# A change to a kernel

A Trainium2 kernel in raw Bass. Each change is traced through the code before it is run; then its result is given, and at the end why.

## The inputs

From the reference program:

~~~python
kernel_name = 'mk_metaformer_d2_conv_nhwc512_r4_d45907'
~~~

The reference program's inputs, by name, type and shape:

~~~text
x: float32 [8, 24, 24, 128]
L0_conv_wq_w: float32 [16, 128]
L0_conv_wq_b: float32 [16]
L0_conv_wk_w: float32 [16, 128]
L0_conv_wk_b: float32 [16]
L0_conv_wv_w: float32 [16, 128]
L0_conv_wv_b: float32 [16]
L0_conv_out_w: float32 [128, 16]
L0_conv_out_b: float32 [128]
L0_conv_w_bias_table: float32 [24, 24]
L0_ffn_router: float32 [128, 8]
L0_ffn_shared_gate: float32 [128, 64]
L0_ffn_shared_up: float32 [128, 64]
L0_ffn_shared_down: float32 [64, 128]
L0_ffn_W_gate: float32 [8, 128, 64]
L0_ffn_W_up: float32 [8, 128, 64]
L0_ffn_W_down: float32 [8, 64, 128]
L1_conv_Wq: float32 [128, 16]
L1_conv_Wk: float32 [128, 16]
L1_conv_Wv: float32 [128, 128]
L1_conv_gamma: float32 [1]
L1_ffn_switch_w: float32 [16, 128]
L1_ffn_switch_b: float32 [16]
L1_ffn_expert_w: float32 [16, 128, 128]
L1_ffn_expert_b: float32 [16, 128]
~~~

## The kernel

This version passes the check below. Parts that the changes do not touch are left out, as marked.

~~~python
from contextlib import ExitStack
import concourse.bass as bass
from concourse import mybir
F32 = mybir.dt.float32
F32R = mybir.dt.float32r
BF16 = mybir.dt.bfloat16
I32 = mybir.dt.int32
ALU = mybir.AluOpType
ACT = mybir.ActivationFunctionType
AX = mybir.AxisListType
B, S, C = 8, 24, 128
SS = S * S
N = B * SS
P = 128
NT = N // P
# ... lines 16 to 24 left out
GT = 9
# ... lines 26 to 28 left out
EPS_C, EPS_T = 1e-6, 1e-5
K_ID, K_TRI, K_ONE, K_DIAG, K_SEL, K_SGN, K_PRI, K_EB = 0, 128, 256, 384, 480, 992, 994, 1026
K_N = K_EB + 16
K_COLS = K_N + NT
class Steps:
    def __init__(self, eng, sem):
        self.eng, self.sem, self.base, self.n = eng, sem, 0, 0
    def did(self, ins):
        ins.then_inc(self.sem, 1)
        self.n += 1
    def wait(self):
        self.eng.wait_ge(self.sem, self.base + self.n)
    def enter(self, i, per):
        self.start, self.per = self.base + self.n, per
        self.base, self.n = self.start + i * per, 0
    def leave(self, trips):
        assert self.n == self.per, (self.n, self.per)
        self.base, self.n = self.start + trips * self.per, 0
def metaformer_kernel(nc, A, out):
    ctx = ExitStack()
    with ctx:
# ... lines 50 to 61 left out
        R = sb("R", [P, NT, C])
# ... lines 63 to 65 left out
        NG = NT // GT
        st_all = sb("st", [P, NG, GT, 6])
        sm_all = sb("sm", [P, NG, 6, GT])
        rstd_all = sb("rstd", [P, NG, GT])
        st, sm, rstd = ([a[:, g] for g in range(NG)] for a in (st_all, sm_all, rstd_all))
# ... lines 71 to 75 left out
        psum = [ctx.enter_context(nc.psum_tensor(f"ps{j}", [P, 1024], F32)) for j in range(4)]
# ... lines 77 to 79 left out
        def norm_stats(d, src, n, p, rows, eps, var_ok, mean=0.5):
            for t in range(n):
                ins = nc.vector.bn_stats(st[p][:rows, t, :], src[:, t, :])
            norm_moments(d, ins, n, p, rows, eps, var_ok, mean)
        def norm_moments(d, ins, n, p, rows, eps, var_ok, mean=0.5):
            moments(d, ins, st[p][:rows, 0:n, :], sm[p], n, rows, eps, var_ok, mean)
        def moments(d, ins, s, m, n, rows, eps, var_ok, mean):
            d.did(ins)
# ... lines 88 to 100 left out
        NORM_STEPS = 7
        def norm_rstd(n, p, rows, rstd_ok):
            nc.gpsimd.tensor_tensor(rstd[p][:rows, :n], sm[p][:rows, 5, :n], neg_half[:rows, :n],
                                    ALU.pow).then_inc(rstd_ok, 1)
        def norm_apply(src, n, p, rows, xn_ok):
            for t in range(n):
                ins = nc.vector.tensor_scalar(xn[p][:rows, t, :], src[:, t, :], sm[p][:rows, 4, t:t + 1],
                                              rstd[p][:rows, t:t + 1], ALU.subtract, ALU.mult)
            ins.then_inc(xn_ok, 1)
# ... lines 110 to 135 left out
        xall = stage1.enter_context(nc.sbuf_tensor("xall", [G96, B * T96, C], F32))
        NB1 = B * T96
        st1 = stage1.enter_context(nc.sbuf_tensor("st1", [G96, NB1, 6], F32))
# ... lines 139 to 154 left out
        with nc.Block() as block:
            @block.sync
            def _(sp):
# ... lines 158 to 171 left out
                sp.dma_start(R[:], A["x"].rearrange("b h w c -> (b h w) c").rearrange(
# ... lines 173 to 197 left out
            def _(dve):
                d = Steps(dve, dve1)
                def variances(i):
                    for b in (2 * i, 2 * i + 1):
                        dve.wait_ge(xa_in[b], 16)
                        for t in range(T96 * b, T96 * (b + 1)):
                            ins = nc.vector.bn_stats(st1[:, t, :], xall[:, t, :])
                    d.did(ins)
# ... lines 206 to 294 left out
        ksub, eks, ekvs, eqs, tab, wmix = (sem(n) for n in "ksub eks ekvs eqs tab wmix".split())
        mix_ps, qTs, y_ok, tok_ps, tok_ok, ones2 = (sem(n) for n in "mix_ps qTs y_ok tok_ps tok_ok ones2".split())
        y_in = sems("y_in")
        TOK = (6, 7, 0, 1)
        dve2 = sem("dve2")
        kv4 = kvq[:].rearrange("p b t (x d) -> p b t x d", x=3)
        split_h = sem("split_h")
        def btd(a):
            return a[:].rearrange("p b (t d) -> p b t d", t=T96)
        def half(a, h):
            return a[:, 4 * h:4 * h + 4].rearrange("p b (t d) -> p b t d", t=T96)
        var3, rs3, dve3, nm3 = (sem(n) for n in "var3 rs3 dve3 nm3".split())
        xn3 = sems("xn3")
        nmr3 = [lsb(f"nmr3_{g}", [P, GT]) for g in range(2)]
        with nc.Block() as block:
            @block.vector
            def _(dve):
                d = Steps(dve, dve2)
                f = Steps(dve, dve3)
                def stats3(n):
                    dve.wait_ge(tok_ok, n + 1)
                    for t in range(3 * n, 3 * n + 3):
                        ins = nc.vector.bn_stats(st[t // GT][:, t % GT, :], R[:, t, :])
                    if n % 3 == 2:
                        norm_moments(f, ins, GT, n // 3, P, EPS_T, var3, mean=-0.5 if n < 6 else 0.5)
                d.did(nc.vector.tensor_reduce(kx[:], kv4[:, :, :, 0, :].rearrange("p b t d -> p t d b"), AX.X, ALU.max))
                d.wait()
                for h in range(2):
                    nc.vector.tensor_tensor(half(ek, h), kv4[:, 4 * h:4 * h + 4, :, 0, :],
                                            kx[:].unsqueeze(1).to_broadcast([G96, 4, T96, HID]),
                                            ALU.subtract).then_inc(ksub, 1)
                dve.wait_ge(eqs, 1)
                d.did(nc.vector.tensor_scalar(eq[:], eq[:], 1.0, None, ALU.add))
                dve.wait_ge(tab, 1)
                dve.wait_ge(ldk, 16)
                nc.vector.tensor_tensor(Wmix[:].rearrange("p (k i) -> p k i", k=4),
                                        konst[:G96, K_DIAG:K_DIAG + G96].rearrange("p (k i) -> p k i", k=4),
                                        tabT[:].unsqueeze(1).to_broadcast([G96, 4, S]), ALU.mult).then_inc(wmix, 1)
                for h in range(2):
                    dve.wait_ge(eks, h + 1)
                    nc.vector.tensor_tensor(half(ekv, h), half(ek, h), kv4[:, 4 * h:4 * h + 4, :, 1, :],
                                            ALU.mult).then_inc(ekvs, 1)
                for h in range(2):
                    m = mt[:, 2 * h:2 * h + 2]
                    dve.wait_ge(qTs, h + 1)
                    d.did(nc.vector.tensor_tensor(m[:, 1], bank[3 * h][:TD, :CH], m[:, 0], ALU.mult))
                    d.wait()
                    d.did(nc.vector.reciprocal(m[:, 0], m[:, 1]))
                    d.wait()
                    nc.vector.tensor_tensor(y[h][:], bank[3 * h + 1][:TD, :CH], m[:, 0], ALU.mult).then_inc(y_ok, 1)
                dve.wait_ge(split_h, 1)
                dve.wait_ge(ldr, 16)
                nc.vector.tensor_tensor(gu_w[1][:], wstage[:], gu_w[0][:].bitcast(F32), ALU.subtract)
                for i in range(2):
                    for j in range(NT // 6):
                        n = NT // 6 * i + j
                        dve.wait_ge(tok_ps, n + 1)
                        nc.vector.tensor_tensor(R[:, 3 * n:3 * n + 3, :], R[:, 3 * n:3 * n + 3, :],
                                                bank[TOK[n % len(TOK)]][:, :CH].rearrange("p (t c) -> p t c", c=C),
# ... lines 354 to 360 stand in the diff
                nc.scalar.activation(tabT[:], tabT[:], ACT.Exp).then_inc(tab, 1)
                nc.scalar.activation(btd(eq), kv4[:, :, :, 2, :], ACT.Exp, scale=-1.0).then_inc(eqs, 1)
                for h in range(2):
                    act.wait_ge(ksub, h + 1)
                    nc.scalar.activation(ek[:, 4 * h:4 * h + 4], ek[:, 4 * h:4 * h + 4], ACT.Exp).then_inc(eks, 1)
                for h in range(2):
                    act.wait_ge(mix_ps, h + 1)
                    nc.scalar.activation(mt[:, 2 * h], bank[3 * h + 2][:TD, :CH], ACT.Copy).then_inc(qTs, 1)
                act.wait_ge(ones2, 1)
                for h in range(2):
                    act.wait_ge(y_ok, h + 1)
                    for t in range(1, T96, 2):
                        to = ytok[0:HID, :].rearrange("d (b t n) -> d b t n", b=B, t=T96)
                        act.dma_start(to[:, 4 * h:4 * h + 4, t, :],
                                      y[h][t * HID:(t + 1) * HID, :].rearrange("d (b n) -> d b n", b=4)
                                      ).then_inc(y_in[h], 16)
                    if h == 0:
                        act.wait_ge(lds, 16)
                        nc.scalar.activation(gu_w[0][:], wstage[:], ACT.Copy).then_inc(split_h, 1)
                for g in range(2):
                    act.wait_ge(nm3, g + 1)
                    for t in range(GT):
                        ins = nc.scalar.activation(xn[g][:, t, :], R[:, GT * g + t, :], ACT.Identity,
                                                   bias=nmr3[g][:, t:t + 1], scale=rstd[g][:, t:t + 1])
                        if t % 3 == 2:
                            ins.then_inc(xn3[g], 1)
# ... lines 387 to 393 stand in the diff
                        pool.wait_ge(rs3, g + 1)
                        nc.gpsimd.tensor_tensor(nmr3[g][:], sm[g][:, 4, :], rstd[g][:], ALU.mult).then_inc(nm3, 1)
            @block.sync
            def _(sp):
                sp.dma_start(wd[:, 0:NB2 - 1, :], A["wd"].rearrange("(k p) c -> p k c", p=P)).then_inc(ld2, 16)
                sp.dma_start(wd[0:H2, NB2 - 1, :], A["wd_s"]).then_inc(ld2, 16)
                sp.dma_start(rt2[:], A["rt2"]).then_inc(ld2, 16)
                sp.wait_ge(ones2, 1)
                for h in range(2):
                    sp.wait_ge(y_ok, h + 1)
                    for t in range(0, T96, 2):
                        to = ytok[0:HID, :].rearrange("d (b t n) -> d b t n", b=B, t=T96)
                        sp.dma_start(to[:, 4 * h:4 * h + 4, t, :],
                                     y[h][t * HID:(t + 1) * HID, :].rearrange("d (b n) -> d b n", b=4)
                                     ).then_inc(y_in[h], 16)
                sp.dma_start(rt1[:], A["rt1"]).then_inc(ld2, 16)
                sp.dma_start(rb1[:], A["rb1"].rearrange("(o e) -> o e", o=1).to_broadcast([P, E1])).then_inc(ld2, 16)
                sp.dma_start(gam[:], A["gam"].rearrange("(o e) -> o e", o=1).to_broadcast([P, 1])).then_inc(ld2, 16)
                sp.dma_start(ew[:], A["ew"]).then_inc(ld2, 16)
                sp.dma_start(eb[:], A["eb"].rearrange("(o e) c -> o e c", o=1).to_broadcast([P, E1, C])).then_inc(ld2, 16)
                sp.dma_start(ebr[:], A["eb"]).then_inc(ld2, 16)
                sp.wait_ge(ld2, 16 * LOADS2)
            @block.tensor
            def _(pe):
                pe.wait_ge(wmix, 1)
                pe.wait_ge(dve2, 2)
                for h in range(2):
                    pe.wait_ge(ekvs, h + 1)
                    for b in range(4):
                        at = slice(b * G96, (b + 1) * G96)
                        nc.tensor.matmul(bank[3 * h][:TD, at], ek[:, 4 * h + b], Wmix[:], start=True, stop=True)
                        nc.tensor.matmul(bank[3 * h + 1][:TD, at], ekv[:, 4 * h + b], Wmix[:], start=True, stop=True)
                        last = nc.tensor.transpose(bank[3 * h + 2][:TD, at], eq[:, 4 * h + b], ident[:G96, :G96])
                    last.then_inc(mix_ps, 1)
                pe.wait_ge(ldo, 32)
                for h in range(2):
                    pe.wait_ge(y_in[h], 16 * T96)
                    for j in range(NT // 6):
                        n = NT // 6 * h + j
                        if n >= len(TOK):
                            pe.wait_ge(tok_ok, n - len(TOK) + 1)
                        for t in range(3):
                            last = nc.tensor.matmul(bank[TOK[n % len(TOK)]][:, t * P:(t + 1) * P],
                                                    ytok[:, (3 * n + t) * P:(3 * n + t + 1) * P], wo[:],
                                                    start=True, stop=True)
                        last.then_inc(tok_ps, 1)
        local.close()
        TRIPS3 = NG // 2
        BEFORE = 2
        var5, rs5, xn5, dve5, k0 = (late_sem(n) for n in "var5 rs5 xn5 dve5 k0".split())
        V = [sb(f"V{p}", [P, NB_SS, C + 1]) for p in range(2)]
        Q = [sb(f"Q{p}", [97, NB_SS * P], F32R) for p in range(3)]
        K = [sb(f"K{p}", [97, NB_SS * P], F32R) for p in range(3)]
        carry = sb("carry", [P, 2, E1])
        lg2 = sb("lg2", [P, NT, E2])
        mx = [sb(f"mx{p}", [P, NB_SS - 1 + P]) for p in range(2)]
        pt_tiles = [wide0[:, p * NB_SS * NB_SS * P:(p + 1) * NB_SS * NB_SS * P].rearrange("j (k i) -> j k i", k=NB_SS)
                    for p in range(2)]
        nomax = sb("nomax", [33, SS])
        sH = [sb(f"sH{p}", [P, SS], F32R) for p in range(2)]
# ... lines 454 to 462 left out
        tr3, xt3, xl3 = (sem(n) for n in "tr3 xt3 xl3".split())
        dve3b, ex3, spl3, cps3, cH3, sl3 = (
            sem(n) for n in "dve3b ex3 spl3 cps3 cH3 sl3".split())
        wz3 = late_sem("wz3")
        cs, cin, cin0 = late_sems("cs", 3), late_sems("cin"), late_sem("cin_first")
        cT = lsb("cT", [E2, N])
        CB = [0, 1, 4, 5, 6, 7]
        TB = 4
        TH = NT // 2
        EARLY = TH // TB
        d8, ex8 = ([a[:, h * TH:(h + 1) * TH] for h in range(2)] for a in (
            lsb("d8", [P, NT, E2]), lsb("ex8", [P, NT, E2])))
        weights = lsb("weights", [P, NT, E2])
        w8 = [lsb(f"w8_{k}", [P, TH, E2]) for k in range(3)]
        col = [lsb(f"col{k}", [P, TH]) for k in range(2)]
        def wide(c):
            return c[:].unsqueeze(2).to_broadcast([P, TH, E2])
        def first_max(d, v, oh, tmp, m):
            pri = konst[:, K_PRI:K_PRI + E2].unsqueeze(1).to_broadcast([P, TH, E2])
            d.did(nc.vector.tensor_tensor(tmp[:], v, wide(m), ALU.is_equal))
            d.wait()
            d.did(nc.vector.tensor_tensor(tmp[:], tmp[:], pri, ALU.mult))
            d.wait()
            d.did(nc.vector.tensor_reduce(m[:], tmp[:], AX.X, ALU.max))
            d.wait()
            d.did(nc.vector.tensor_tensor(oh[:], tmp[:], wide(m), ALU.is_equal))
            d.wait()
        def choose(d, h):
            lg = lg2[:, h * TH:(h + 1) * TH, :]
            d.did(nc.vector.tensor_reduce(col[0][:], lg, AX.X, ALU.max))
            d.wait()
            nc.vector.tensor_tensor(d8[h], lg, wide(col[0]), ALU.subtract).then_inc(sl3, 1)
            first_max(d, lg, w8[0], w8[2], col[0])
            d.eng.wait_ge(sl3, h + 1)
            d.did(nc.vector.scalar_tensor_tensor(lg, w8[0][:], -1.0e30, d8[h], ALU.mult, ALU.add))
            d.wait()
            d.did(nc.vector.tensor_reduce(col[1][:], lg, AX.X, ALU.max))
            d.wait()
            first_max(d, lg, w8[1], w8[2], col[1])
            d.did(nc.vector.tensor_tensor(w8[0][:], w8[0][:], w8[1][:], ALU.add))
        def weigh(d, h):
            d.eng.wait_ge(ex3, h + 1)
            d.did(nc.vector.tensor_reduce(col[0][:], ex8[h], AX.X, ALU.add))
            d.wait()
            d.did(nc.vector.reciprocal(col[1][:], col[0][:]))
            d.did(nc.vector.tensor_tensor(w8[1][:], w8[0][:], ex8[h], ALU.mult))
            d.wait()
            nc.vector.tensor_tensor(weights[:, h * TH:(h + 1) * TH], w8[1][:], wide(col[1]),
                                    ALU.mult).then_inc(spl3, 1)
        cB = [pt_tiles[0][:, 0:E2 // 2, 0:CH], pt_tiles[1][:, 0:E2 // 2, P:P + CH]]
        def spread(sp, c, first=0, done=None):
            at = slice(CH * c, CH * (c + 1))
            by_half = combine_w[:, at].rearrange("(k two) n -> two k n", two=2)
            end = E2 // 2 if done is None else first + 1
            for half in range(2):
                sp.dma_start(cB[c % 2][H2 * half:H2 * (half + 1), first:end],
                             by_half[half:half + 1, first:end].to_broadcast([H2, end - first, CH])
                             ).then_inc(cin[c % 2] if done is None else done, 16)
        WB = (0, 4, 5, 6) + (4,) * (NT // TB - EARLY)
        def store_weights(sp, first, end, done):
# ... lines 523 to 530 stand in the diff
                dve.wait_ge(tr3, 3 * (g - 1))
                for t in range(GT):
                    ins = nc.vector.tensor_scalar(xn[g % 2][:, t, :], R[:, GT * g + t, :], sm[g][:, 4, t:t + 1],
                                                  rstd[g][:, t:t + 1], ALU.subtract, ALU.mult)
                    if t % 3 == 2:
                        ins.then_inc(xn3[g % 2], 1)
            def low_halves3(g):
                for u in range(3 * g, 3 * g + 3):
                    dve.wait_ge(xt3, u + 1)
                    at = slice(CH * u, CH * (u + 1))
                    nc.vector.tensor_tensor(xTL[:, at], bank[CB[u % 6]][:, :CH], xTH[:, at].bitcast(F32),
                                            ALU.subtract).then_inc(xl3, 1)
            def keep_logits(g):
                u = 3 * g + 2
                dve.wait_ge(lm3[u % 2], u // 2 + 1)
# ... lines 546 to 551 stand in the diff
            keep_logits(0)
            apply(3)
            keep_logits(1)
            dve.wait_ge(lg3[1], 1)
            d = Steps(dve, dve3b)
            choose(d, 0)
            weigh(d, 0)
            for g in range(2, NG):
                low_halves3(g)
                keep_logits(g)
            dve.wait_ge(lg3[1], 2)
            choose(d, 1)
            return d
        def weights_copy(act, b):
            act.wait_ge(cps3, b + 1)
            nc.scalar.activation(cT[:, b * TB * P:(b + 1) * TB * P], bank[WB[b]][:E2, :], ACT.Copy).then_inc(cH3, 1)
        def router_scalar(act):
            for i in range(TRIPS3):
                for u in range(6):
                    q, n = u % 2, 3 * i + u // 2
                    if (i, u) == (1, 2):
                        act.wait_ge(sl3, 1)
                        nc.scalar.activation(ex8[0], d8[0], ACT.Exp).then_inc(ex3, 1)
                    act.wait_ge(tr3, 6 * i + u + 1)
                    if n:
                        act.wait_ge(lm3[q], n)
                    nc.scalar.activation(xTf[q][:], bank[CB[u]][:, :CH], ACT.Copy)
                    nc.scalar.activation(xTH[:, slice(CH * (6 * i + u), CH * (6 * i + u + 1))], bank[CB[u]][:, :CH],
                                         ACT.Copy).then_inc(xt3, 1)
                    if (i, u) == (1, 4):
                        weights_copy(act, 0)
            for b in range(1, EARLY):
                weights_copy(act, b)
            act.wait_ge(sl3, 2)
            nc.scalar.activation(ex8[1], d8[1], ACT.Exp).then_inc(ex3, 1)
            nc.scalar.activation(once[0:1, 0:1], konst[0:1, K_ID:K_ID + 1], ACT.Silu)
        def weights_transposed(b):
            for t in range(TB):
                last = nc.tensor.transpose(bank[WB[b]][:E2, t * P:(t + 1) * P], weights[:, b * TB + t, :], ident)
            last.then_inc(cps3, 1)
        def router_tensor(pe):
            def logits(i, u):
                q = u % 2
                pe.wait_ge(xt3, 6 * i + u + 1)
                if u % 3 == 0 and i:
                    pe.wait_ge(lg3[u // 3], i)
                for t in range(3):
                    k = 3 * (u % 3) + t
                    last = nc.tensor.matmul(bank[2 + u // 3][:, k * E2:(k + 1) * E2], xTf[q][:, t * P:(t + 1) * P],
                                            rt2[:], start=True, stop=True)
                last.then_inc(lm3[q], 1)
            for i in range(TRIPS3):
                for u in range(6):
                    pe.wait_ge(xn3[u // 3], 3 * i + u % 3 + 1)
                    if i:
                        pe.wait_ge(xl3, u + 1)
                    for t in range(3):
                        last = nc.tensor.transpose(bank[CB[u]][:, t * P:(t + 1) * P],
                                                   xn[u // 3][:, 3 * (u % 3) + t, :], ident)
# ... lines 611 to 619 left out
            for b in range(1, EARLY):
# ... lines 621 to 637 left out
        ZFILLS = SLOTS // (SR * 12) + NT // 12
# ... lines 639 to 646 left out
            return v // (NB2 - 1) * NB2 + v % (NB2 - 1)
        def rows(u):
            return H2 if shared(u) else P
        STATS_AT, RSTD_AT, NORM_AT = (20, 37), (25, 42), (28, 46)
        FIRST_T, FIRST_QK = (32, 34, 36), (38, 40, 42, 44)
        FIRST_E = ((46, 4), (47, 7), (48, 4), (50, 4), (52, 4), (52, 7), (54, 4), (56, 4), (57, 7), (58, 4))
        JB = [(k * P, min(P, SS - k * P)) for k in range(NB_SS)]
        def energy_halves(u):
            return [j for j, (at, _) in enumerate(FIRST_E) if at == u]
        def halves_in(b, u):
            return max((j + 1 for j, (at, b_) in enumerate(FIRST_E) if b_ == b and at < u), default=0)
        FILLS, QK_FILLS = 27, 15
        LATE_W = (4, 6, 8, 10, 12)
        def rows_to(sp, n):
            q = n % 3
            sp.dma_start(Q[q][0:64, :SS].bitcast(F32), sQK[n % 2][0:64, :].bitcast(F32)).then_inc(qk_in[n % 2], 16)
            sp.dma_start(K[q][0:64, :SS].bitcast(F32), sQK[n % 2][64:128, :].bitcast(F32)).then_inc(qk_in[n % 2], 16)
        def moe_gpsimd(pool):
                z = Steps(pool, k0)
                firsts = [(K[q][:], 0.0) for q in range(3)] + [(Q[q][64:97, :], 0.0) for q in range(3)]
                firsts += [(Q[q][r:r + 1, :], -1.0) for q in range(3) for r in (64, 96)]
                firsts += [(Q[q][:, SS:], 0.0) for q in range(3)]
                firsts += [(V[p][64:P, NB_SS - 1, :C], 0.0) for p in range(2)]
                firsts += [(V[p][:, :, C:C + 1], 1.0) for p in range(2)] + [(carry[:], 0.0)]
                firsts += [(mx[p][:], 0.0) for p in range(2)] + [(nomax[:], 0.0)]
                firsts += [(pt_tiles[p][64:P, NB_SS - 1, :], 0.0) for p in range(2)]
                firsts += [(pt_tiles[0][:, :, SS:], 0.0), (pt_tiles[1][:, :, :P - SS % P], 0.0)]
                for u in range(UNITS):
                    if shared(u):
                        continue
                    v, c = pair(u), u // NB2
                    if u == 0:
                        pool.wait_ge(cin0, 32)
                    else:
                        pool.wait_ge(cin[c % 2], 32 * (c // 2 + 1))
                    pool.wait_ge(s_ok, u + 1)
                    if v >= 2:
                        pool.wait_ge(h_ok, pair_unit(v - 2) + 1)
                    nc.gpsimd.tensor_tensor(t4[v % 2], cB[c % 2][:, u % NB2, :], s4[u % 2], ALU.mult).then_inc(t_ok, 1)
                    if v == 8:
                        nc.gpsimd.memset(zrow, 0.0).then_inc(z4, 1)
                    elif u in RSTD_AT:
                        g = RSTD_AT.index(u)
                        pool.wait_ge(var5, g + 1)
                        norm_rstd(GT, g, P, rs5)
                    elif v > 8 and z.n < len(firsts) and u - 1 not in RSTD_AT:
                        ap, value = firsts[z.n]
                        pool.wait_ge(t_ok, v + 1)
                        z.did(nc.gpsimd.memset(ap.bitcast(F32), value))
                        z.wait()
                assert z.n == len(firsts) == FILLS
                z.wait()
        def moe_sync(sp):
                store_weights(sp, 0, 1, cs[0])
                sp.wait_ge(cs[0], 16)
                spread(sp, 0, 0, cin0)
                spread(sp, 0, 1)
                store_weights(sp, 1, EARLY, cs[1])
                sp.wait_ge(cs[1], 16)
# ... lines 706 to 714 stand in the diff
                    sp.wait_ge(t_ok, (NB2 - 1) * (c - 1))
                    spread(sp, c)
                    if c in (CHUNKS - 3, CHUNKS - 2):
                        n = c - CHUNKS + 3
                        sp.wait_ge(k0, QK_FILLS)
                        sp.wait_ge(sth, 2 * (n + 1))
                        rows_to(sp, n)
                    for k in range(4 * (c - 4), min(4 * (c - 3), SLOTS // (SR * 12))):
                        sp.dma_start(slots[k * SR * 12:(k + 1) * SR * 12, :].rearrange("(p t) c -> p t c", t=12),
                                     zrow[:SR]).then_inc(zf4, 16)
                    if c - 8 in range(NT // 12):
                        first = SLOTS + (c - 8) * P * 12
                        sp.dma_start(slots[first:first + P * 12, :].rearrange("(p t) c -> p t c", t=12),
                                     zrow).then_inc(zf4, 16)
                sp.wait_ge(zf4, 16 * ZFILLS)
                for done in early_sems:
                    sp.sem_clear(done)
        def moe_tensor(pe):
                def product3(o, w, at):
                    nc.tensor.matmul(o, gu_w[0][:, w], xTH[:, at], start=True, stop=False)
                    nc.tensor.matmul(o, gu_w[0][:, w], xTL[:, at], start=False, stop=False)
                    return nc.tensor.matmul(o, gu_w[1][:, w], xTH[:, at], start=False, stop=True)
                def feed(u):
                    c, k = divmod(u, NB2)
                    tokens = slice(CH * c, CH * (c + 1))
                    if u >= 2:
                        pe.wait_ge(s_ok, u - 1)
                        if shared(u - 2):
                            pe.wait_ge(h_ok, u - 1)
                    product3(bank[u % 2][:, :CH], slice(2 * k * P, (2 * k + 1) * P), tokens).then_inc(g_ps, 1)
                    if not shared(u):
                        v = pair(u)
                        if v >= 2:
                            pe.wait_ge(h_ok, pair_unit(v - 2) + 1)
                        product3(bank[2 + v % 2][:, :CH], slice((2 * k + 1) * P, (2 * k + 2) * P), tokens).then_inc(u_ps, 1)
                def down(u):
                    c, k = divmod(u, NB2)
                    o, q = bank[5 + c % 2][:, :CH], u % 3
                    if k == 0 and c >= 2:
                        pe.wait_ge(yS, c - 1)
                    pe.wait_ge(h_ok, u + 1)
                    nc.tensor.matmul(o, wd[:, k, :], h4[q], start=k == 0, stop=k == NB2 - 1).then_inc(dn, 1)
                def first_transposes(c):
                    pe.wait_ge(xn5, 1)
                    if c:
                        pe.wait_ge(t_lo, c)
                    for t in range(3):
                        last = nc.tensor.transpose(bank[4][:, t * P:(t + 1) * P], xn[0][:, 3 * c + t, :], ident)
                    last.then_inc(t_ps, 1)
                def first_qk(n, h):
                    pe.wait_ge(t_lo, 3)
                    if n or h:
                        pe.wait_ge(sth, 2 * n + h)
                    w = slice(W_QK, W_QK + C)
                    o = bank[4][:, :HALF]
                    at = slice(n * SS + h * HALF, n * SS + (h + 1) * HALF)
                    nc.tensor.matmul(o, gu_w[0][:, w], hT[:, at], start=True, stop=False)
                    nc.tensor.matmul(o, gu_w[0][:, w], lT[:, at], start=False, stop=False)
                    nc.tensor.matmul(o, gu_w[1][:, w], hT[:, at], start=False, stop=True).then_inc(qkh, 1)
# ... lines 774 to 799 left out
                pe.wait_ge(wz3, 1)
                for u in range(UNITS + LAG):
# ... lines 802 to 808 left out
                    if u in LATE_W:
                        b = EARLY + LATE_W.index(u)
# ... lines 811 to 822 left out
        def moe_scalar(act):
# ... lines 824 to 838 left out
                for u in range(UNITS + LAG + 1):
                    if u + 1 < UNITS:
                        silu(u + 1)
                    if u in LATE_W:
                        weights_copy(act, EARLY + LATE_W.index(u))
# ... lines 844 to 861 left out
        def moe_vector(dve, d3):
# ... lines 863 to 873 left out
                def residual(c):
                    dve.wait_ge(zt, c + 1)
                    at = slice(3 * c, 3 * c + 3)
                    nc.vector.tensor_tensor(R[:, at, :], R[:, at, :], bank[7][:, :CH].rearrange("p (t c) -> p t c", c=C),
                                            ALU.add).then_inc(R_ok, 1)
                def stats(g, part):
                    if part == 0:
                        dve.wait_ge(R_ok, 3 * (g + 1))
                    for t in range(3 * part, 3 * part + 3):
                        ins = nc.vector.bn_stats(st[g][:, t, :], R[:, GT * g + t, :])
                    if part == 2:
                        norm_moments(f, ins, GT, g, P, EPS_C, var5)
                def normalised(g, part):
                    if part == 0:
                        dve.wait_ge(rs5, g + 1)
                    for t in range(3 * part, 3 * part + 3):
                        ins = nc.vector.tensor_scalar(xn[g][:, t, :], R[:, GT * g + t, :], sm[g][:, 4, t:t + 1],
                                                      rstd[g][:, t:t + 1], ALU.subtract, ALU.mult)
                    if part == 2:
                        ins.then_inc(xn5, 1)
# ... lines 894 to 914 left out
                f = Steps(dve, dve5)
# ... lines 916 to 944 left out
        gidx = sb("gidx", [P, NT], I32)
        prob = sb("prob", [P, NT])
# ... lines 947 to 969 left out
        ROUTED = NG - 1
# ... lines 971 to 988 left out
            return max((adds_by(i) for i in range(j) if set(step_banks(i)) & set(step_banks(j))), default=0)
        NYE = 6
        xe = [xe_all[:SR, e * CH:(e + 1) * CH].rearrange("p (t c) -> p t c", c=C) for e in range(NXE)]
        fetched = [xn[0][:], xn[1][:], wide0[:, GT * C:2 * GT * C].rearrange("p (t c) -> p t c", c=C)]
        xeT = [wide0[:, 2 * GT * C + q * CH:2 * GT * C + (q + 1) * CH] for q in range(NBANK)]
        spare = wide0[:SR, 2 * GT * C + NBANK * CH:]
        ye = [spare[:, e * CH:(e + 1) * CH].rearrange("p (t c) -> p t c", c=C) for e in range(NYE)]
        dense_w = lsb("dense_w", [P, GT, E1])
        drop_w = lsb("drop_w", [P, GT])
        wT = lsb("wT", [E1, GT * P])
        xTd = lsb("xTd", [P, GT * P])
        stT = st_all[:, 2:4].rearrange("p g t s -> p (g t) s")
        smT = [lsb("smT2", [P, 6, 13]), lsb("smT3", [P, 6, 5])]
        rstdT, nmrT = lsb("rstdT", [P, 18]), lsb("nmrT", [P, 18])
        routing = dict(lg=[*lg, lsb("lgT", [P, 13, E1]), lg[1]], lx=[*lx, lsb("lxT", [P, 13, E1]), lx[1]],
                       w1=[*w1, lsb("w1T", [P, 13, E1]), w1[1]], oh=[*oh, lsb("ohT", [P, 13, E1], BF16), oh[1]],
                       cm=[*cm, lsb("cmT", [P, 8, 13]), cm[1]])
        xnT, trT, cpT, lcT, bsT = (late_sem(n) for n in "xnT trT cpT lcT bsT".split())
        in7, st7 = late_sems("in7", E1), late_sems("st7", NYE)
        tr7, xt7, ym7, ye7 = (late_sem(n) for n in "tr7 xt7 ym7 ye7".split())
        dw9, wt9, wc9, q9, s9, b9 = (late_sem(n) for n in "dw9 wt9 wc9 q9 s9 b9".split())
        ga8 = late_sems("ga8", ROUTED * 3)
        r8, d8o, o8 = late_sem("r8"), late_sem("d8o"), late_sem("o8")
        rows_in = slots[0:SLOTS, :].rearrange("(e p t) c -> e p t c", e=E1, t=3)
        rows_out = slots[SLOTS + N:, :].rearrange("(e p t) c -> e p t c", e=E1, t=3)
        out_t = out.rearrange("b h w c -> (b h w) c").rearrange("(t p) c -> p t c", p=P)
        def halves(ap, rows=P):
            return ap[:rows].rearrange("r (h n) -> r h n", h=2)[:, :, :HALF]
        def i_blocks(n):
            g, odd = n // 2, n % 2
            if not odd:
                return [(k * P, m, GT * g + k, 0) for k, (_, m) in enumerate(JB)]
            return [(0, P // 2, GT * g + NB_SS - 1, P // 2)] + [
                ((k + 1) * P, P, GT * g + NB_SS + k, 0) for k in range(NB_SS - 1)]
        def tiles(g):
            return slice(GT * g, GT * (g + 1))
        def ahead(n):
            g, chunks = ((n + 3) // 2, (0, 1)) if n % 2 else ((n + 2) // 2, (2,))
            return (g, chunks) if 0 <= g < NG else (None, ())
        def behind(n, lag):
            g = (n - lag) // 2
            return g if (n - lag) % 2 == 0 and 0 <= g < NG else None
        def xn_buffer(g):
            return xn[g % 2] if g < NG - 1 else wide0[:, :GT * C].rearrange("p (t c) -> p t c", c=C)
        def l_bank(g, c):
            return bank[2] if (g, c) == (1, 2) else bank[4 + c % 2]
        def router_in(g, c):
            return xTf[(3 * g + c) % 2]
        def group_size(g):
            return GROUP[g][1] - GROUP[g][0]
        def route(what, g):
            a = routing[what][g]
            return a[:, :, :group_size(g)] if what == "cm" else a[:, :group_size(g), :]
        def tail_xn(t):
            return xn[0][:, t - FIRST2, :] if t < DENSE0 else wide0[:, (t - DENSE0) * C:(t - DENSE0 + 1) * C]
        def tail_xT(c):
            first, end = TAIL[c]
            return xTf[c % 2][:] if first < DENSE0 else xTd[:, (first - DENSE0) * P:(end - DENSE0) * P]
        def per_expert(c, n=GT):
            return c.unsqueeze(2).to_broadcast([P, n, E1])
# ... lines 1049 to 1055 stand in the diff
                    pool.wait_ge(var5, g + 1)
                    pool.wait_ge(xn5, g - 1)
                    norm_rstd(GT, p, P, rs5)
                    pool.wait_ge(rs5, g + 1)
                    pool.wait_ge(t_ps, 3 * (g - 1))
                    for t in range(GT):
                        ins = nc.gpsimd.tensor_scalar(xn[p][:, t, :], R[:, GT * g + t, :], sm[p][:, 4, t:t + 1],
                                                      rstd[p][:, t:t + 1], ALU.subtract, ALU.mult)
                    ins.then_inc(xn5, 1)
                def scatter(g, ts):
                    if ts[0] == 0:
                        pool.wait_ge(sx6, g + 1)
                    for t in ts:
                        nc.gpsimd.indirect_dma_start(
                            slots, bass.IndirectOffsetOnAxis(sidx[g % 2][:, t:t + 1], 0),
                            xn_buffer(g)[:, t, :], None).then_inc(sc6[g % 2], 16)
                def rstd6(g):
                    p = g % 2
                    pool.wait_ge(var6, g + 1)
                    norm_rstd(GT, p, P, rs6)
                    pool.wait_ge(rs6, 2 * g + 1)
                    nc.gpsimd.tensor_tensor(nmr[p][:], sm[p][:, 4, :], rstd[p][:], ALU.mult).then_inc(rs6, 1)
                def rstd_tail(g):
                    n, at = group_size(g), slice(GROUP[g][0] - FIRST2, GROUP[g][1] - FIRST2)
                    pool.wait_ge(var6, g + 1)
                    nc.gpsimd.tensor_tensor(rstdT[:, at], smT[g - 2][:, 5, :], neg_half[:, :n], ALU.pow).then_inc(rs6, 1)
                    pool.wait_ge(rs6, 2 * g + 1)
                    nc.gpsimd.tensor_tensor(nmrT[:, at], smT[g - 2][:, 4, :], rstdT[:, at], ALU.mult).then_inc(rs6, 1)
                pool.wait_ge(zf4, 16 * ZFILLS)
                rstd6(0)
                rstd6(1)
                scatter(0, range(GT))
                rstd_tail(2)
                scatter(1, range(0, SPLIT))
                rstd_tail(3)
                scatter(1, range(SPLIT, GT))
                scatter(2, range(GT))
                pool.wait_ge(pv, NB_SS * B)
                for j in range(NYE):
                    pool.wait_ge(st7[j], 16 * len(range(j, E1, NYE)))
                for t in range(GT * ROUTED):
                    nc.gpsimd.indirect_dma_start(
                        fetched[t // GT][:, t % GT, :], None, slots,
                        bass.IndirectOffsetOnAxis(gidx[:, t:t + 1], 0)).then_inc(ga8[t // 3], 16)
            @block.sync
            def _(sp):
                moe_sync(sp)
                sp.wait_ge(k0, FILLS)
                for n in range(2, B):
                    q = n % 3
                    sp.wait_ge(st_ok, n - 1)
                    if n >= 3:
                        sp.wait_ge(et_ps, NB_SS * (n - 2))
                    rows_to(sp, n)
                    if n >= 3:
                        sp.dma_start(K[q][64:97, :SS].bitcast(F32), nomax[:]).then_inc(no_max, 16)
                sp.wait_ge(sc6[0], 16 * GT * 2)
                sp.wait_ge(sc6[1], 16 * GT)
                for e in range(E1):
                    if e >= NXE:
                        sp.wait_ge(tr7, e - NXE + 1)
                    sp.dma_start(xe[e % NXE], rows_in[e]).then_inc(in7[e], 16)
                def put_dense(first, end, done):
                    sp.wait_ge(d8o, done)
                    sp.dma_start(out_t[:, first:end, :], R[:, first:end, :]).then_inc(o8, 16)
                def put_part(part):
                    at = slice(3 * part, 3 * part + 3)
                    sp.wait_ge(r8, part + 1)
                    sp.dma_start(out_t[:, at, :], R[:, at, :]).then_inc(o8, 16)
# ... lines 1125 to 1128 left out
                put_dense(31, NT, 2)
# ... lines 1130 to 1133 left out
            def _(dve):
                d = Steps(dve, dve5)
                o_step = Steps(dve, rr5)
                r = Steps(dve, r6)
# ... lines 1138 to 1155 left out
                def attended(n, ks):
# ... lines 1157 to 1164 left out
                    for k in ks:
                        _, m, tile, lo = blocks[k]
                        o = bank[6 + k // 3][lo:lo + m, k % 3 * (C + 1):k % 3 * (C + 1) + C]
                        at = R[lo:lo + m, tile, :]
# ... lines 1169 to 1237 left out
                def place_index(g):
# ... lines 1239 to 1244 left out
                    trash = konst[:, K_N:K_N + NT][:, at]
# ... lines 1246 to 1271 left out
                d.base = BEFORE * NORM_STEPS
# ... lines 1273 to 1275 left out
                for n in range(B):
                    stats = n + 2 if n in (0, 1) else behind(n, 3)
                    for k in range(NB_SS):
# ... lines 1279 to 1284 left out
                        if stats is not None and k < 3:
# ... lines 1286 to 1291 left out
                            for t in range(3 * k, 3 * k + 3):
                                to = st[stats % 2][:, t, :] if stats < 2 or n < 2 else stT[:, t, :]
                                ins = nc.vector.bn_stats(to, R[:, GT * stats + t, :])
# ... lines 1295 to 1313 left out
                    if stats is not None and n < B - 1:
                        norm_moments(d, ins, GT, stats % 2, P, EPS_C if n in (0, 1) else EPS_T,
# ... lines 1316 to 1323 left out
                def stats_tail(first, end):
                    for t in range(first, end):
                        ins = nc.vector.bn_stats(stT[:, t - FIRST2, :], R[:, t, :])
                    return ins
                def moments_tail(g, ins):
                    first, end = GROUP[g]
                    moments(d, ins, stT[:, first - FIRST2:end - FIRST2, :], smT[g - 2], end - first, P, EPS_T, var6, -0.5)
# ... lines 1331 to 1350 left out
                def combine(part):
                    dve.wait_ge(ga8[part], 16 * 3)
                    for t in range(3 * part, 3 * part + 3):
                        ins = nc.vector.scalar_tensor_tensor(R[:, t, :], fetched[t // GT][:, t % GT, :], prob[:, t:t + 1],
                                                             R[:, t, :], ALU.mult, ALU.add)
                    ins.then_inc(r8, 1)
                count, latest = 0, {}
                def add_to(t, of, weight):
# ... lines 1359 to 1361 left out
                    at = R[:, t, :]
# ... lines 1363 to 1383 left out
                def add_expert_bias(first, end, b, done, last=True):
                    dve.wait_ge(b9, done)
                    dve.wait_ge(s9, count)
                    ins = nc.vector.tensor_tensor(R[:, first:end, :], R[:, first:end, :],
                                                  bank[b][:, :(end - first) * C].rearrange("p (t c) -> p t c", c=C), ALU.add)
                    if last:
                        ins.then_inc(d8o, 1)
# ... lines 1391 to 1422 left out
                add_expert_bias(35, NT, 5, 2)
# ... lines 1424 to 1426 left out
            def _(act):
# ... lines 1428 to 1444 left out
                for n in range(B):
                    g = behind(n, 4)
                    for k in range(NB_SS):
# ... lines 1448 to 1470 left out
                        if g is not None and k < 3:
# ... lines 1472 to 1474 left out
                            for t in range(3 * k, 3 * k + 3):
                                ins = nc.scalar.activation(xn_buffer(g)[:, t, :], R[:, GT * g + t, :], ACT.Identity,
                                                           bias=nmr[g % 2][:, t:t + 1], scale=rstd[g % 2][:, t:t + 1])
                            ins.then_inc(xn6, 1)
                        if k == 3 and 0 <= n < B:
# ... lines 1480 to 1482 left out
                            for kk, (_, m) in enumerate(JB):
                                at = kk // 4 * 512 + kk % 4 * C
                                ins = nc.scalar.activation(V[n % 2][:m, kk, :C], psum[2][:m, at:at + C], ACT.Copy,
                                                           scale=gam[:m])
                            ins.then_inc(v_ok, 1)
# ... lines 1488 to 1496 left out
                def normalise_tail(c):
                    first, end = TAIL[c]
                    for t in range(first, end):
                        i = t - FIRST2
                        ins = nc.scalar.activation(tail_xn(t), R[:, t, :], ACT.Identity, bias=nmrT[:, i:i + 1],
                                                   scale=rstdT[:, i:i + 1])
                    ins.then_inc(xnT, 1)
# ... lines 1504 to 1546 left out
            def _(pe):
# ... lines 1548 to 1798 left out
                weights_across(35, NT, 5)
# ... lines 1800 to 1802 left out
                expert_bias(35, NT, 5)
# ... lines 1804 to 1806 left out
def constants():
# ... lines 1808 to 1823 left out
    k[:, K_N:K_N + NT] = SLOTS + np.arange(NT)[None, :] * P + row[:, None]
# ... lines 1825 to 1861 left out
~~~

## The check

Each version is built for the chip and then run in the instruction-level simulator with its race detector on. The run must end, and the outputs must be finite and agree with the reference within bounds. A version can fail by a data race, a semaphore race, a deadlock, NaN or inf, wrong values, a read of memory that it has not written, or a refusal by the build. The simulator fills memory that was never written with NaN and refuses most reads of bytes that still belong to an earlier tile.

## Change 1, to the kernel above

~~~diff
--- before.py
+++ after.py
@@ -354,7 +354,6 @@
                                                 ALU.add).then_inc(tok_ok, 1)
                         if n:
                             stats3(n - 1)
-                stats3(NT // 3 - 1)
             @block.scalar
             def _(act):
                 act.wait_ge(ldt, 64)
@@ -387,7 +386,7 @@
             @block.gpsimd
             def _(pool):
                 nc.gpsimd.memset(ytok[:, :2 * SS], 1.0).then_inc(ones2, 1)
-                for g in range(NG):
+                for g in range(NG - 1):
                     pool.wait_ge(var3, g + 1)
                     norm_rstd(GT, g, P, rs3)
                     if g < 2:
@@ -523,8 +522,12 @@
             at = slice(first * TB * P, end * TB * P)
             sp.wait_ge(cH3, end)
             sp.dma_start(combine_w[:, at], cT[:, at]).then_inc(done, 16)
-        def router_gpsimd():
+        def router_gpsimd(pool):
             nc.gpsimd.memset(wd[H2:P, NB2 - 1, :], 0.0).then_inc(wz3, 1)
+            pool.wait_ge(wz3, 1)
+            pool.wait_ge(var3, NG)
+            norm_rstd(GT, NG - 1, P, rs3)
+            pool.wait_ge(rs3, NG)
         def router_vector(dve):
             def apply(g):
                 dve.wait_ge(rs3, g + 1)
@@ -546,6 +549,11 @@
                 nc.vector.tensor_copy(lg2[:, GT * g:GT * (g + 1), :],
                                       bank[2 + g % 2][:, :GT * E2].rearrange("p (t e) -> p t e", e=E2)
                                       ).then_inc(lg3[g % 2], 1)
+            f = Steps(dve, dve3)
+            f.n = (NG - 1) * NORM_STEPS
+            for t in range(GT - 3, GT):
+                ins = nc.vector.bn_stats(st[NG - 1][:, t, :], R[:, GT * (NG - 1) + t, :])
+            norm_moments(f, ins, GT, NG - 1, P, EPS_T, var3)
             low_halves3(0)
             apply(2)
             low_halves3(1)
@@ -706,9 +714,9 @@
                 spread(sp, 1)
                 sp.wait_ge(t_ok, NB2 - 1)
                 spread(sp, 2)
-                store_weights(sp, EARLY, NT // TB, cs[2])
                 sp.wait_ge(t_ok, 2 * (NB2 - 1))
                 spread(sp, 3)
+                store_weights(sp, EARLY, NT // TB, cs[2])
                 sp.wait_ge(cs[2], 16)
                 sp.wait_ge(z4, 1)
                 for c in range(4, CHUNKS):
@@ -1049,7 +1057,7 @@
         with nc.Block() as block:
             @block.gpsimd
             def _(pool):
-                router_gpsimd()
+                router_gpsimd(pool)
                 moe_gpsimd(pool)
                 for g in range(BEFORE, NG):
                     p = g % 2
~~~

### Trace

1. The diff by hunk.
- 354: removes `stats3(NT // 3 - 1)` from the token block on Vector. This covers `tok_ok`, `st[3]`, `R` tiles 33..35, `sm[3]`, `dve3`, `var3`.
- 387: the Pool loop of that block runs over `range(NG - 1)`, touching `var3`, `rs3`, `sm[3]`, `rstd[3]`.
- 523: `router_gpsimd(pool)` gains waits on `wz3`, `var3`, `rs3` and one `norm_rstd` for group 3.
- 546: `router_vector` gains three `bn_stats` and one `norm_moments`, with a `Steps` on `dve3` preset by `f.n`.
- 706: `store_weights(sp, EARLY, NT // TB, cs[2])` moves behind `spread(sp, 3)`. Touched: `combine_w`, `cT`, `cH3`, `t_ok`, `cB[1]`.
- 1049: the call now passes `pool`.

2. Indices of the moved statistics. N = 8*576 = 4608, so NT = 36 and NG = 4. The token loop runs n = 0..11, and `stats3(n - 1)` runs for 0..10. Call 9 covers tiles 27..29 and call 10 covers 30..32, filling `st[3]` entries 0..5. The removed call 11 covered tiles 33..35, entries 6..8. The new code has t in 6..8 with `R[:, GT * (NG - 1) + t, :]`, which is tiles 33..35. All nine entries of `st[3]` are written before the moments read them. The mean argument was 0.5 for n = 11, since `-0.5 if n < 6 else 0.5`, and the default is `mean=0.5`. `EPS_T` and `var3` also agree.

3. Step count of `dve3`. In the old block `norm_moments` ran at n = 2, 5, 8, 11; now it runs at 2, 5, 8. With `NORM_STEPS = 7` the semaphore stands at 21 when the block ends. The body of `moments` is partly left out, but `d.base = BEFORE * NORM_STEPS` continues a counter after two groups the same way, so 7 per group is confirmed there. The new object has base 0, n = 21. `d.did(ins)` makes it 22 and the next wait asks for 22, which only the last new `bn_stats` can reach. Too low a preset would have let waits pass early; 21 is exact.

4. The removed block held `dve.wait_ge(tok_ok, 12)`. Who now orders the n = 11 add into R tiles 33..35 before the new `bn_stats`? The add is followed by `stats3(10)`, which waits only for `tok_ok` 11 and issues three `bn_stats`. Then the block ends. The Trainium skill warns that the Vector DRAIN does not make a same-engine read-after-write safe, though one intervening Vector op removed the staleness measured there. What stands between is the end of one `nc.Block()` and the start of the next. Does that boundary wait for completion? The token block opens with a `tensor_reduce` of `kv4` on Vector with no wait, while Scalar reads the same `kvq` for `btd(eq)` with no wait of its own for it. Both consume data from the previous block, so the boundary is relied on as an all-engine barrier. Whether each engine is also drained there is not in a printed line. This remains the main residue.

5. The same add reads `bank[TOK[3]]`, bank 1. The router's PE writes bank 1 at u = 1 after `xn3[0]` reaches 2, a signal from Scalar that says nothing of the add. Previously Vector had itself waited for `tok_ok` 12 before leaving the block; now only the boundary covers it. Three `bn_stats` follow the add on the in-order Vector queue before that boundary. With the boundary as a barrier the read is ordered, so this rests on the same point as step 4.

6. Pool values. In the token block g = 0, 1, 2 wait for `var3` 1, 2, 3 and bring `rs3` to 3. `nm3` gets its two increments for g < 2. Nobody in that block waits for `rs3` 4. In the router block Pool does its memset, waits `wz3` 1, waits `var3` 4, raises `rs3` to 4 and waits for it. Vector raises `var3` to 4 at its head, before any wait on another engine in the printed lines. `apply(2)` needs `rs3` 3, already there; `apply(3)` needs 4. Its readers of `sm[3]` row 4 and `rstd[3]` are covered by the chain Vector to `var3` to Pool to `rs3` to Vector.

7. Could the waits form a cycle? Pool blocks on `var3` 4. Vector's moments use its own `dve3` steps in the printed part. PE's first trip needs `xn3[0]` 1..3, set by Scalar earlier, and `low_halves3(0)` needs `xt3` from Scalar. Nothing before `apply(3)` needs Pool. PE's `wz3` wait is served by the memset, which is ahead of Pool's new waits. No cycle appears.

8. Operand legality. `bn_stats` and the power on `sm`/`rstd` are the same calls as before, all in SBUF for Pool. `neg_half` is used again by later `norm_rstd` calls, so it is alive. `st`, `sm` and `rstd` come from `sb`, not `lsb`, so `local.close()` does not free them.

9. Semaphore clears. `sp.sem_clear(done)` runs over `early_sems` after `zf4`; `var3`, `rs3` and `dve3` may be among them. `zf4` is fed after `z4`, set by Pool at v = 8, behind its new waits in program order. The clears also follow waits on `t_ok`, and Pool's products wait for `h_ok` and `s_ok`. `apply(3)` needs Pool's `rs3`, and the late expert weights come from `weigh` after the new moments; they reach SP through `cps3`, `cH3` and `cs[2]`. So Vector's `dve3` waits lie before the clear.

10. The moved store. TH = 18, TB = 4, EARLY = 4, so stores 0 and 1..3 cover 16 tiles, tokens 0..2047. CH = 3*128 = 384, since one chunk is three tiles. `spread(sp, 3)` reads 1152..1535, inside the early part, after `sp.wait_ge(cs[1], 16)`. Chunk 4 ends at 1920, also inside. Chunk 5 ends at 2304 and needs the late store, whose `cs[2]` wait still stands before the c = 4 loop. The write region 2048..4607 does not meet chunk 3's read.

11. Buffer reuse for chunk 3: it goes to `cB[1]` over chunk 1. `E2 // 2` = 4 routed pairs per chunk matches `NB2 - 1`, and `sp.wait_ge(t_ok, 2 * (NB2 - 1))` = 8 means the products of chunks 0 and 1 are done. That wait still precedes the spread. `cin[1]` gets 32 from chunk 1 and 64 in all from chunk 3, and Pool waits 32 and 64.

12. Can the store now come too late? `cH3` must reach 9, from Scalar's copies at u = 4, 6, 8, 10, 12. Pool at the routed units of u = 10..14 uses chunk 2, already spread, so those units proceed. Chunk 3 no longer waits for the store, which loosens the chain. `cT` has no printed writer of those columns other than `weights_copy`. Closed by `sp.wait_ge(cH3, end)`.

13. Weighing. Counts, indices, buffers and semaphore values agree. The riskiest new access is the `bn_stats` read of R tiles 33..35, with the bank 1 reuse beside it, ordered only by the block boundary after the removed `tok_ok` 12 wait. The unguarded `kv4` reads at the head of the token block indicate that this boundary orders engines. If it did not drain Vector, a data race would be met first. The forecast is a pass.

Verdict before the run: it passes the check (chance of passing: 82 in 100).

### Result

The version passed the check.

## Why change 1 passed

A near version failed with a data race:

~~~text
RaceCondition: Serialization hazard (Pool instruction with Q7 core 0 writing SBUF partitions 64-79 then Pool instruction with Q7 core 4 writing SBUF partitions 64-79): the earlier instruction is Pool instruction #28 and engine Pool is only synchronized with Pool instructions through #27 when the current instruction issues; two Q7 cores both reading, or both writing, the same 16 SBUF partitions at the same time can corrupt data and hang the Pool engine (seen on trn2 hardware). Make the Pool engine wait for the earlier instruction's completion before it issues the current one.
Earlier instruction:
[cut]
~~~

From that version to this one:

~~~diff
--- before.py
+++ after.py
@@ -525,6 +525,8 @@
         def router_gpsimd(pool):
             nc.gpsimd.memset(wd[H2:P, NB2 - 1, :], 0.0).then_inc(wz3, 1)
+            pool.wait_ge(wz3, 1)
             pool.wait_ge(var3, NG)
             norm_rstd(GT, NG - 1, P, rs3)
+            pool.wait_ge(rs3, NG)
         def router_vector(dve):
             def apply(g):
~~~

The easiest place to break is Pool's new pair in `router_gpsimd`. `nc.gpsimd.memset(wd[H2:P, NB2 - 1, :], 0.0)` starts at partition H2. H2 is 64, since `cB` is filled in two halves of H2 over 128 rows. Q7 cores are counted from the operand's start partition, so core 0 writes 64-79. `norm_rstd(GT, NG - 1, P, rs3)` starts at 0, so its core 4 writes 64-79. The tensors differ, but the partitions are the same. The message states the rule: two cores must not both write the same 16 partitions at once, so Pool must wait for the earlier completion. `pool.wait_ge(wz3, 1)` does so.

The near version lacks that line. Its `var3` wait proves only Vector's progress. The cores and partitions reported fit the memset (likely #28) followed by the power instruction. The other added line, `pool.wait_ge(rs3, NG)`, comes after that pair and cannot order it. Leaving out that line alone is not run.

In the earlier kernel, the first Pool product followed the memset behind `pool.wait_ge(s_ok, u + 1)`. PE's `pe.wait_ge(wz3, 1)` stands ahead of its unit loop, so that chain likely carried the memset's completion. The added `norm_rstd` runs before that chain.

The trace in hindsight. The forecast was right, but no step named the hazard that the near version shows. Step 6 lists "waits `wz3` 1" only as part of a chain and step 7 only as a cycle question; step 8 calls the operands legal without mapping partitions to Q7 cores.

The recount agrees: `dve3` is 3*7 = 21, TOK[11 % 4] is bank 1, and chunk 3 is tokens 1152..1535.

Steps 11 and 12 use E2 // 2 = 4 and units 10..14 for chunk 2, which rest on constants left out. Step 3 leans on a partly hidden `moments`; steps 4 and 5 lean on an unprinted block boundary. The pass settles that the checker accepts that boundary; it settles nothing about the chip.

To carry over. When a Pool instruction is added beside another, map each operand's 16-partition groups from its own start partition, even for unrelated tensors, and look for a wait on the earlier instruction's completion wherever different cores meet.
